# A change to a kernel

A Trainium2 kernel in raw Bass. Each change is traced through the code before it is run; then its result is given, and at the end why.

## The inputs

From the reference program:

~~~python
kernel_name = 'mk_vit_tower_cls_d1_tok_img768_r4_34ed23'
~~~

The reference program's inputs, by name, type and shape:

~~~text
x: float32 [16, 128, 128, 3]
cls_tok: float32 [1, 1, 192]
L0_tok_W: float32 [768, 192]
L0_tok_b: float32 [192]
L0_attn_Wq: float32 [12, 192, 16]
L0_attn_Wk: float32 [12, 192, 16]
L0_attn_Wv: float32 [12, 192, 16]
L0_attn_bq: float32 [12, 16]
L0_attn_bk: float32 [12, 16]
L0_attn_bv: float32 [12, 16]
L0_attn_Wo: float32 [192, 192]
L0_attn_bo: float32 [192]
L0_ffn_slot_params: float32 [192, 8, 4]
L0_ffn_scale: float32 []
L0_ffn_W_down: float32 [8, 192, 24]
L0_ffn_b_down: float32 [8, 24]
L0_ffn_W_up: float32 [8, 24, 192]
L0_ffn_b_up: float32 [8, 192]
~~~

## The kernel

This version passes the check below. Parts that the changes do not touch are left out, as marked.

~~~python
from contextlib import ExitStack
import concourse.bass as bass
from concourse import mybir
F32 = mybir.dt.float32
BF16 = mybir.dt.bfloat16
ALU = mybir.AluOpType
ACT = mybir.ActivationFunctionType
AX = mybir.AxisListType
B, NPATCH, D, PIX = 16, 64, 192, 768
HEADS, HD = 12, 16
TOK = NPATCH + 1
EXPERTS, SLOTS, HID = 8, 4, 24
NS = EXPERTS * SLOTS
PAIRS = B // 2
KC = 2
DC = D // KC
PC = PIX // 128
HC = HEADS // KC
HP = HEADS // 2
VW = 2 * HD + 2
QW = 32
NG = EXPERTS // 4
GROUPS = B // 4
EARLY_IMAGES = B - 4
ACT_HEADS = 3
SM_SCALE = HD ** -0.5
LN_EPS = 1e-5
L2_EPS = 1e-6
MASKED = -1e30
FIELDS_A = [("cls", D), ("btok", D), ("bo", D), ("bv", D), ("bq", KC), ("bk", KC), ("scale", 1)]
FIELDS_B = [("wq", KC * D), ("wk", KC * D), ("wv", KC * D)]
FIELDS_C = [("wo", KC * D), ("slots", KC * NS), ("wdown", KC * EXPERTS * QW), ("wup", NG * D), ("bdown", NG), ("bup", D)]
# ... lines 33 to 40 left out
def vit_tower_kernel(nc, xt, wtok, pack_a, pack_b, pack_c, out_tok, out_cls):
    with ExitStack() as ctx:
        def sb(name, shape, dt=F32):
            return ctx.enter_context(nc.sbuf_tensor(name, shape, dt))
        def sem(name):
            return ctx.enter_context(nc.semaphore(name))
        ident = sb("ident", [128, 128])
# ... lines 48 to 53 left out
        powers = sb("powers", [128, 3])
        halves = sb("halves", [DC, KC, SLOTS])
        wt = sb("wt", [128, PC, D])
# ... lines 57 to 78 left out
        xt_first = sb("xt_first", [128, PC, 128])
        xt_next = sb("xt_next", [128, PC, 128])
# ... lines 81 to 90 left out
        s_max = sb("s_max", [128, HEADS])
        s_sub = sb("s_sub", [128, HEADS, TOK])
        probs = sb("probs", [128, HEADS, NPATCH])
        probs_cls = sb("probs_cls", [128, HEADS])
        probs_t = sb("probs_t", [128, HP, 128])
        probs_cls_t = sb("probs_cls_t", [HEADS, 128])
# ... lines 97 to 99 left out
        ln2_bn = sb("ln2_bn", [128, 6])
        ln2_mv = sb("ln2_mv", [128, 2])
        ln2_s = sb("ln2_s", [128, 7])
        xn = sb("xn", [128, D])
        xn_t = sb("xn_t", [DC, KC, 129])
# ... lines 105 to 116 left out
        h_all = sb("h_all", [128, PAIRS, D])
# ... lines 118 to 129 left out
        cls_h = sb("cls_h", [64, D])
        c2_bn = sb("c2_bn", [64, 6])
        c2_mv = sb("c2_mv", [64, 2])
        c2_s = sb("c2_s", [64, 7])
        cls_xn = sb("cls_xn", [64, D])
        cls_xn_t = sb("cls_xn_t", [DC, KC, 64])
# ... lines 136 to 139 left out
        cc = sb("cc", [64, 4, NS])
        cls_comb_t = sb("cls_comb_t", [128, GROUPS, B])
        cls_out = sb("cls_out", [B, D])
        warm = sb("warm", [128, 1])
        bank = [ctx.enter_context(nc.psum_tensor(f"bank{i}", [128, 512], F32)) for i in (4, 5, 6, 7)]
        s_ps = ctx.enter_context(nc.psum_tensor("s_ps", [128, KC, 512], F32))
        pt_ps = ctx.enter_context(nc.psum_tensor("pt_ps", [128, 2, 512], F32))
        qx_ps, kl_ps, vm_ps, o_ps = bank
        cls_ps = pt_ps[:, 0, :]
        cls_end_ps = s_ps[:, 1, :]
        hid_ps = s_ps[:, 0, :]
        ys_bank = [s_ps[:, 1, :], pt_ps[:, 0, :], pt_ps[:, 1, :], s_ps[:, 0, :]]
        y_bank = [o_ps, pt_ps[:, 0, :], pt_ps[:, 1, :]]
        yc_ps = s_ps[:, 1, :]
        in_first, in_next, in_wt, in_a, in_b, in_c = (sem(n) for n in (
            "in_first", "in_next", "in_wt", "in_a", "in_b", "in_c"))
        const_a, hidden_zero, slot_step, cls_step = (sem(n) for n in ("const_a", "hidden_zero", "slot_step", "cls_step"))
        cls_values, cls_bo, cls_xn_col, slot_inv_ready = (sem(n) for n in (
            "cls_values", "cls_bo", "cls_xn_col", "slot_inv_ready"))
        (tok_done, ln1t_done, qk_done, v_done, s_done, pta_done, ptb_done, pv_done, ot_done, wo_done, xnt_done,
         ll_done, dc_done, xx_done) = (sem(n) for n in (
             "tok_done", "ln1t_done", "qk_done", "v_done", "s_done", "pta_done", "ptb_done", "pv_done", "ot_done",
# ... lines 162 to 173 left out
        hid_done, hid_ready, ys_done, ys_ready, y_done, y_ready, yc_done, yc_ready, out_sp, out_act = (sem(n) for n in (
            "hid_done", "hid_ready", "ys_done", "ys_ready", "y_done", "y_ready", "yc_done", "yc_ready",
            "out_sp", "out_act"))
        SLOT_STEPS = 10
        IDENT, POWERS, HEAD_MASK, CAUSAL, CLS_HEADS, SLOT_MASK, CONSTANTS = 2, 5, 8, 12, 15, 18, 23
        LN1_STEPS, LN2_STEPS = 5, 7
# ... lines 180 to 182 left out
        CLS = {name: i + 1 for i, name in enumerate(names)}
        def has(eng, s, n):
            if not isinstance(n, int) or n > 0:
                eng.wait_ge(s, n)
        def settled(eng):
            eng.sem_inc(passed, 1)
        def capped(n):
            return min(n, PAIRS) if isinstance(n, int) else n
        def all_slots(eng, run):
            def peeled(first, end):
                for t in range(first, end):
                    run(t, lambda k: 0 <= t + k < PAIRS)
            peeled(-2, 2)
            with eng.Fori(2, PAIRS - 2) as t:
                run(t, lambda k: True)
            peeled(PAIRS - 2, PAIRS - 1)
        block = ctx.enter_context(nc.Block())
        @block.sync
        def _(sp):
            sp.dma_start(wt[:, :, :], wtok).then_inc(in_wt, 16)
            sp.dma_start(xt_first[:, :, :], xt[0]).then_inc(in_first, 16)
            sp.dma_start(pb[:, :], pack_b).then_inc(in_b, 16)
            sp.dma_start(xt_next[:, :, :], xt[1]).then_inc(in_next, 16)
            sp.dma_start(pc[:, :], pack_c).then_inc(in_c, 16)
            with sp.Fori(2, PAIRS) as p:
                sp.wait_ge(tok_done, p)
                sp.dma_start(xt_next[:, :, :], xt[p]).then_inc(in_next, 16)
            for first, end in ((0, 3), (3, PAIRS - 2), (PAIRS - 1, PAIRS)):
                sp.wait_ge(y_ready, end)
                sp.dma_start(out_tok[:, first:end, :], h_all[:, first:end, :]).then_inc(out_sp, 16)
            sp.wait_ge(yc_ready, 1)
            sp.dma_start(out_cls, cls_out[:, :]).then_inc(out_sp, 16)
            sp.wait_ge(out_sp, 16 * 4)
        @block.gpsimd
        def _(pool):
# ... lines 218 to 248 left out
            def power(dst, src, exponents, step, n):
                pool.wait_ge(step, n)
                pool.tensor_tensor(dst, src, exponents, ALU.pow).then_inc(step, 1)
            def slot(t, there):
                early = isinstance(t, int)
                if early and t == -2:
                    power(c_rstd[:, 1:2], c_rstd[:, 0:1], powers[0:64, 0:1], cls_step, CLS["var_eps"])
                if early and t == -1:
                    power(slot_ss[:, :, :], slot_ss[:, :, :], halves[:, :, :], slot_step, 6)
                if there(-1):
                    power(ln2_s[:, 2:4], ln2_s[:, 0:2], powers[:, 1:3], ln2_step, LN2_STEPS * (t - 1) + 3)
                if there(2):
                    p = t + 2
                    power(ln1_rstd[:, 1:2], ln1_rstd[:, 0:1], powers[:, 0:1], ln1_step, LN1_STEPS * p + 3)
                    if early and p == 0:
                        pool.wait_ge(in_a, 16)
                    pool.wait_ge(h_ready, p + 1)
                    pool.tensor_tensor(h_all[:, p, :], h_tok[:, :], b_o, ALU.add).then_inc(hbo_ready, 1)
                if early and t == -1:
                    power(c2_s[:, 2:4], c2_s[:, 0:2], powers[0:64, 1:3], cls_step, CLS["norm2_3"])
                if there(-1):
                    p = t - 1
                    pool.wait_ge(disp_ready, p + 1)
                    has(pool, xx_done, p)
                    settled(pool)
                    pool.tensor_scalar(disp_cls[:, :], ident[0:64, 0:64], disp[:, 128:129], None,
                                       ALU.mult).then_inc(dcls_ready, 1)
# ... lines 276 to 279 left out
        def _(pe):
            mm, tr = pe.matmul, pe.transpose
            def two_transposes(dst, src, rows):
                for kc in range(KC):
                    last = tr(dst[0:DC, kc * rows:(kc + 1) * rows], src[0:rows, kc * DC:(kc + 1) * DC],
                              ident[0:rows, 0:rows])
                return last
            def two_chunks(dst, lhs, rhs, first=True):
                for kc in range(KC):
                    last = mm(dst, lhs(kc), rhs(kc), start=first and kc == 0, stop=kc == KC - 1)
                return last
            def cls_part(result):
                if result == "ln_turned":
                    pe.wait_ge(cls_step, CLS["ln"])
                    two_transposes(cls_ps, cls_ln, 64).then_inc(cls_step, 1)
                if result == "v_ps":
                    pe.wait_ge(in_b, 16)
                    pe.wait_ge(cls_step, CLS["ln_t"])
                    two_chunks(cls_ps[0:64, 0:D], lambda k: cls_ln_t[:, k, :], lambda k: w_v[:, k, :])\
                        .then_inc(cls_step, 1)
                if result == "v_turned":
                    pe.wait_ge(cls_step, CLS["v_heads"])
                    two_transposes(cls_ps, cls_v, 64).then_inc(cls_step, 1)
                if result == "wo_ps":
                    pe.wait_ge(in_c, 16)
                    pe.wait_ge(cls_step, CLS["v_t"])
                    two_chunks(cls_ps[0:64, 0:D], lambda k: cls_v_t[:, k, :], lambda k: w_o[:, k, :])\
                        .then_inc(cls_step, 1)
                if result == "xn_turned":
                    pe.wait_ge(cls_step, CLS["xn"])
                    two_transposes(cls_ps, cls_xn, 64).then_inc(cls_step, 1)
                if result == "logits":
                    two_chunks(cls_end_ps[0:64, 0:NS], lambda k: cls_xn_t[:, k, :], lambda k: slot_dirs[:, k, 0, :])\
                        .then_inc(cls_step, 1)
                if result == "comb_turned":
                    pe.wait_ge(cls_step, CLS["comb"])
                    tr(cls_end_ps[:, 0:64], cc[:, :, :].rearrange("p b s -> p (b s)"), ident[0:64, 0:64])\
                        .then_inc(cls_step, 1)
            def queries_and_keys(p):
                pe.wait_ge(ln1t_ready, p + 1)
                has(pe, combt_ready, p - 2)
                has(pe, dispt_ready, p - 2)
                has(pe, ctxt_ready, p - 1)
                for m in range(KC):
                    q_rhs = lambda k: ln1_t[:, k, :, 1:TOK]
                    k_rhs = lambda k: ln1_t[:, k, :, :]
                    two_chunks(qx_ps[0:DC, m * 128:(m + 1) * 128], lambda k: w_q[:, k, m * DC:(m + 1) * DC], q_rhs)
                    last = two_chunks(kl_ps[0:DC, m * 2 * TOK:(m + 1) * 2 * TOK],
                                      lambda k: w_k[:, k, m * DC:(m + 1) * DC], k_rhs)
                last.then_inc(qk_done, 1)
            def embedding(p, first=False):
                if first:
                    pe.wait_ge(in_wt, 16)
                    pe.wait_ge(in_first, 16)
                else:
                    pe.wait_ge(in_next, 16 * p)
                has(pe, slots_ready, p - 3)
                has(pe, v_ready, p - 1)
                x = xt_first if first else xt_next
                for c in range(PC):
                    last = mm(vm_ps[:, 0:D], x[:, c, :], wt[:, c, :], start=c == 0, stop=c == PC - 1)
                last.then_inc(tok_done, 1)
            def values(p):
                has(pe, h_ready, capped(p + 2))
                two_chunks(vm_ps[0:64, 0:D], lambda k: ln1_t[:, k, 0, 1:TOK], lambda k: w_v[:, k, :])
                two_chunks(vm_ps[64:128, 0:D], lambda k: ln1_t[:, k, 1, 1:TOK], lambda k: w_v[:, k, :])\
                    .then_inc(v_done, 1)
            def scores(p, m, early):
                if m == 0:
                    if early and p == 0:
                        pe.wait_ge(const_a, CAUSAL)
                    has(pe, ssub_ready, p)
                    pe.wait_ge(q_ready, p + 1)
                    pe.wait_ge(km_act_ready, p + 1)
                    pe.wait_ge(km_dve_ready, p + 1)
                dst = s_ps[:, m, 0:HC * TOK]
                mm(dst, ident_b[:, :], causal[:, :, :].rearrange("p h j -> p (h j)"), start=True, stop=False,
                   skip_group_check=True)
                for b in range(2):
                    last = mm(s_ps[64 * b:64 * b + 64, m, 0:HC * TOK], q_t[:, m, 64 * b:64 * b + 64],
                              k_heads[:, m, b, :, :].rearrange("d h j -> d (h j)"), start=False, stop=True,
                              skip_group_check=True)
                if m == KC - 1:
                    last.then_inc(s_done, 1)
            def turn_probs(p):
                pe.wait_ge(probs_ready, p + 1)
                has(pe, pta_ready, p)
                for i in range(4):
                    last = tr(pt_ps[:, 0, i * 128:(i + 1) * 128],
                              probs[:, 2 * i:2 * i + 2, :].rearrange("p h j -> p (h j)"), ident[:, :])
                last.then_inc(pta_done, 1)
                has(pe, ptb_ready, p)
                for i in range(4, HP):
                    tr(pt_ps[:, 1, (i - 4) * 128:(i - 3) * 128],
                       probs[:, 2 * i:2 * i + 2, :].rearrange("p h j -> p (h j)"), ident[:, :])
                tr(pt_ps[0:HEADS, 1, 256:384], probs_cls[:, :], ident[:, :]).then_inc(ptb_done, 1)
            def context(p, early):
                has(pe, h1_ready, p)
                pe.wait_ge(pta_ready, p + 1)
# ... lines 379 to 403 left out
            def turn_norm2(p):
                pe.wait_ge(ln2_step, LN2_STEPS * (p + 1))
                has(pe, q_ready, capped(p + 3))
                two_transposes(qx_ps, xn, 128).then_inc(xnt_done, 1)
            def logits(p, early):
                pe.wait_ge(xnt_ready, p + 1)
                has(pe, k_ready, capped(p + 3))
                if early and p == 0:
                    pe.wait_ge(cls_xn_col, 1)
                    pe.wait_ge(const_a, SLOT_MASK)
                    pe.wait_ge(slot_step, SLOT_STEPS)
                two_chunks(kl_ps[:, 0:NS], lambda k: xn_t[:, k, 0:128], lambda k: slot_dirs[:, k, 0, :])
                mm(kl_ps[0:64, 64:64 + 129], ident_b[0:64, 0:64], slot_mask[:, :], start=True, stop=False)
                two_chunks(kl_ps[0:64, 64:64 + 129],
                           lambda k: slot_dirs[:, k, :, :].rearrange("p b s -> p (b s)"),
                           lambda k: xn_t[:, k, :], first=False).then_inc(ll_done, 1)
            def turn_weights(p):
                pe.wait_ge(disp_ready, p + 1)
                pe.wait_ge(comb_ready, p + 1)
                settled(pe)
                tr(qx_ps[:, 128:256], comb[:, :, :, :].rearrange("p c b s -> p (c b s)"), ident[:, :])
                tr(qx_ps[:, 0:64], disp[:, 0:128], ident[0:64, 0:64]).then_inc(dc_done, 1)
            def slot_inputs(p):
                pe.wait_ge(dispt_ready, p + 1)
                pe.wait_ge(dcls_ready, p + 1)
                has(pe, v_ready, capped(p + 3))
                for kc in range(KC):
                    mm(vm_ps[0:DC, kc * 64:(kc + 1) * 64], xn[:, kc * DC:(kc + 1) * DC], disp_t[:, :],
                       start=True, stop=False)
                    last = mm(vm_ps[0:DC, kc * 64:(kc + 1) * 64], cls_xn[:, kc * DC:(kc + 1) * DC],
                              disp_cls[:, :], start=False, stop=True)
                last.then_inc(xx_done, 1)
            def slot(t, there):
                early = isinstance(t, int)
                if there(1):
                    queries_and_keys(t + 1)
                if early and t == -1:
                    cls_part("v_turned")
                if there(2):
                    embedding(t + 2, early and t == -2)
                if early and t == -2:
                    pe.wait_ge(const_a, IDENT)
                    cls_part("ln_turned")
                    cls_part("v_ps")
                if early and t == -1:
                    cls_part("wo_ps")
                if early and t == 0:
                    cls_part("xn_turned")
                if there(-1):
                    turn_norm2(t - 1)
                if there(0):
                    if early and t == 0:
                        pe.wait_ge(cls_xn_col, 1)
                    turn_probs(t)
                if there(-1):
                    logits(t - 1, early)
                if there(0):
                    context(t, early)
                if there(1):
                    values(t + 1)
                    scores(t + 1, 0, early)
                if there(-1):
                    turn_weights(t - 1)
                if there(0):
                    turn_context(t)
# ... lines 469 to 476 left out
            def hidden_units(images):
                for n in range(EXPERTS):
                    g, j = divmod(n, 4)
                    at = g * 64 + images.start * SLOTS
                    last = two_chunks(hid_ps[32 * j:32 * j + 32, at:at + len(images) * SLOTS],
                                      lambda k: w_down[:, k, n, :],
                                      lambda k: slots_t[:, k, images.start:images.stop, n * SLOTS:(n + 1) * SLOTS])
                last.then_inc(hid_done, 1)
# ... lines 485 to 499 left out
            def cls_outputs(c):
                pe.wait_ge(ys_ready, c + 1)
                last = mm(yc_ps[0:B, 0:D], cls_comb_t[:, c, :], y_slots[:, c, :], start=c == 0, stop=c == GROUPS - 1)
                if c == GROUPS - 1:
                    last.then_inc(yc_done, 1)
            all_slots(pe, slot)
            pe.wait_ge(ssub_ready, PAIRS)
            pe.wait_ge(slots_ready, EARLY_IMAGES // 2)
            hidden_units(range(0, EARLY_IMAGES))
            cls_part("logits")
# ... lines 510 to 519 left out
            pe.wait_ge(cls_step, CLS["comb_t"])
            for c in range(GROUPS - 1):
                slot_outputs(c)
            turn_norm2(PAIRS - 1)
            for p in range(2):
                token_outputs(p)
            logits(PAIRS - 1, True)
# ... lines 527 to 538 left out
            cls_outputs(GROUPS - 1)
        @block.vector
        def _(dve):
            dve.memset(v_pairs[:, :, :, :], 0.0).then_inc(slot_step, 1)
            dve.memset(comb[:, :, :, :], 0.0).then_inc(slot_step, 1)
            dve.memset(hidden[:, :, :, :, :], 0.0).then_inc(hidden_zero, 1)
            dve.wait_ge(slot_step, 2)
            dve.memset(v_pairs[0:64, :, :, 2 * HD:2 * HD + 1], 1.0).then_inc(slot_step, 1)
# ... lines 547 to 557 left out
            def cls_value():
                dve.wait_ge(cls_step, CLS["v_ps"])
                dve.tensor_tensor(cls_v[:, :], cls_ps[0:64, 0:D], b_v[0:64], ALU.add).then_inc(cls_step, 1)
                dve.wait_ge(cls_step, CLS["v"])
                dve.tensor_copy(cls_v_heads[:, :, 0:2 * HD], cls_v[0:HEADS].rearrange("h (p w) -> h p w", p=HP))\
                   .then_inc(cls_step, 1)
                dve.wait_ge(cls_step, CLS["v_heads"])
                dve.wait_ge(const_a, CLS_HEADS)
                dve.tensor_tensor(cls_v_heads[:, :, 0:2 * HD], cls_v_heads[:, :, 0:2 * HD],
                                  cls_head_mask[:, :, 0:2 * HD], ALU.mult)
                dve.tensor_copy(cls_v_heads[:, :, 2 * HD:VW], cls_head_mask[:, :, 2 * HD:VW])\
                   .then_inc(cls_values, 1)
            def norm2(bn, mv, s, src, dst, step, base):
                settled(dve)
                dve.bn_stats(bn[:, :], src).then_inc(step, 1)
                dve.wait_ge(step, base + 1)
                settled(dve)
                dve.bn_aggr(mv[:, :], bn[:, :]).then_inc(step, 1)
                dve.wait_ge(step, base + 2)
                dve.tensor_scalar(s[:, 0:1], mv[:, 1:2], LN_EPS, None, ALU.add)
                dve.tensor_scalar(s[:, 1:2], mv[:, 1:2], float(D), None, ALU.mult).then_inc(step, 1)
                dve.wait_ge(step, base + 4)
                dve.tensor_scalar(s[:, 4:5], s[:, 2:3], L2_EPS, s[:, 3:4], ALU.mult, ALU.add).then_inc(step, 1)
                dve.wait_ge(step, base + 5)
                dve.reciprocal(s[:, 5:6], s[:, 4:5]).then_inc(step, 1)
                dve.wait_ge(step, base + 6)
                dve.tensor_scalar(dst, src, mv[:, 0:1], s[:, 5:6], ALU.subtract, ALU.mult).then_inc(step, 1)
            def cls_output():
                dve.wait_ge(cls_step, CLS["wo_ps"])
                dve.tensor_tensor(cls_h[:, :], cls_ps[0:64, 0:D], b_o[0:64], ALU.add).then_inc(cls_bo, 1)
                dve.wait_ge(cls_bo, 1)
                dve.tensor_tensor(cls_h[:, :], cls_h[:, :], cls_in[0:64], ALU.add).then_inc(cls_step, 1)
                dve.wait_ge(cls_step, CLS["h"])
                norm2(c2_bn, c2_mv, c2_s, cls_h[:, :], cls_xn[:, :], cls_step, CLS["h"])
            def cls_largest_logit():
                dve.wait_ge(cls_step, CLS["logits"])
                dve.tensor_reduce(cc_max[:, :], cls_end_ps[0:64, 0:NS], AX.X, ALU.max, negate=True)\
                   .then_inc(cls_step, 1)
# ... lines 596 to 626 left out
                            slot_inv[:, k, :].unsqueeze(1).to_broadcast([DC, EXPERTS, SLOTS]), ALU.mult)
                last.then_inc(slot_step, 1)
            def largest_scores(p):
                dve.wait_ge(s_done, p + 1)
                src = s_ps[:, :, 0:HC * TOK].rearrange("p m (h j) -> p m h j", j=TOK)
                dve.tensor_reduce(s_max[:, :].rearrange("p (m h) -> p m h", m=KC), src, AX.X, ALU.max)\
                   .then_inc(smax_ready, 1)
                dve.wait_ge(smax_ready, p + 1)
                has(dve, probs_ready, p)
                for m in range(KC):
                    last = dve.tensor_tensor(
                        s_sub[:, m * HC:(m + 1) * HC, :], src[:, m],
                        s_max[:, m * HC:(m + 1) * HC].unsqueeze(2).to_broadcast([128, HC, TOK]), ALU.subtract)
                last.then_inc(ssub_ready, 1)
            def residual_and_norm2(p):
                dve.wait_ge(wo_done, p + 1)
                dve.wait_ge(hbo_ready, p + 1)
                dve.tensor_tensor(h_all[:, p, :], o_ps[:, 0:D], h_all[:, p, :], ALU.add).then_inc(h1_ready, 1)
                dve.wait_ge(h1_ready, p + 1)
                has(dve, xx_done, p)
                norm2(ln2_bn, ln2_mv, ln2_s, h_all[:, p, :], xn[:, :], ln2_step, LN2_STEPS * p)
            def spread_keys(p, early):
                dve.wait_ge(k_ready, p + 1)
                has(dve, s_done, p)
                if early and p == 0:
                    dve.wait_ge(const_a, HEAD_MASK)
                for h in range(ACT_HEADS, HC):
                    last = dve.tensor_scalar(k_heads[:, :, :, h, :],
                                             k_t[:, :, :].rearrange("d m (b j) -> d m b j", j=TOK),
                                             head_mask[:, h:h + 1], None, ALU.mult)
                last.then_inc(km_dve_ready, 1)
            def norm1_statistics(p):
                dve.wait_ge(tok_done, p + 1)
                has(dve, hbo_ready, p)
                has(dve, ln1_step, LN1_STEPS * p)
                dve.tensor_tensor(h_tok[:, :], vm_ps[:, 0:D], b_tok, ALU.add).then_inc(h_ready, 1)
                dve.wait_ge(h_ready, p + 1)
                dve.bn_stats(ln1_bn[:, :], h_tok[:, :]).then_inc(ln1_step, 1)
                dve.wait_ge(ln1_step, LN1_STEPS * p + 1)
                settled(dve)
                dve.bn_aggr(ln1_mv[:, :], ln1_bn[:, :]).then_inc(ln1_step, 1)
                dve.wait_ge(ln1_step, LN1_STEPS * p + 2)
                dve.tensor_scalar(ln1_rstd[:, 0:1], ln1_mv[:, 1:2], LN_EPS, None, ALU.add).then_inc(ln1_step, 1)
# ... lines 670 to 674 left out
            def largest_logits(p):
                dve.wait_ge(ll_done, p + 1)
                has(dve, cexp_ready, p)
                has(dve, dexp_ready, p)
                dve.tensor_reduce(c_max[:, :], kl_ps[:, 0:NS], AX.X, ALU.max, negate=True).then_inc(cmax_ready, 1)
                dve.tensor_reduce(d_max[:, :], kl_ps[0:64, 64:64 + 129], AX.X, ALU.max, negate=True)\
                   .then_inc(dmax_ready, 1)
# ... lines 682 to 718 left out
            def slot(t, there):
                early = isinstance(t, int)
                if early and t == -2:
                    cls_norm()
                if there(0):
                    largest_scores(t)
                if there(-1):
                    residual_and_norm2(t - 1)
                if there(1):
                    spread_keys(t + 1, early)
                if there(2):
                    norm1_statistics(t + 2)
                if there(-1):
                    largest_logits(t - 1)
                if there(2):
                    norm1(t + 2)
                if early and t == -2:
                    cls_value()
                    slot_directions()
                if early and t == -1:
                    cls_output()
                if there(-1):
                    routing_weights(t - 1)
                if there(0):
                    normalise_context(t)
                if there(1):
                    spread_values(t + 1)
# ... lines 746 to 775 left out
            dve.tensor_tensor(cls_out[:, :], yc_ps[0:B, 0:D], cls_h[0:B, :], ALU.add).then_inc(yc_ready, 1)
        @block.scalar
        def _(act):
            act.dma_start(pa[:, :], pack_a).then_inc(in_a, 16)
            def halves_of(ps, n):
                return ps[0:DC, 0:2 * n].rearrange("p (k r) -> p k r", k=KC)
            def exponentials(p):
                act.wait_ge(ssub_ready, p + 1)
                has(act, ptb_done, p)
                act.activation(probs[:, :, :], s_sub[:, :, 1:TOK], ACT.Exp, scale=SM_SCALE)
                act.activation(probs_cls[:, :], s_sub[:, :, 0], ACT.Exp, scale=SM_SCALE).then_inc(probs_ready, 1)
            def queries(p):
                act.wait_ge(qk_done, p + 1)
                has(act, s_done, p)
                for m in range(KC):
                    last = act.activation(q_t[:, m, :], qx_ps[0:DC, m * 128:(m + 1) * 128], ACT.Identity,
                                          bias=b_q[0:DC, m:m + 1])
                last.then_inc(q_ready, 1)
# ... lines 794 to 807 left out
            def turned_norm2(p):
                act.wait_ge(xnt_done, p + 1)
                has(act, ll_done, p)
                act.activation(xn_t[:, :, 0:128], halves_of(qx_ps, 128), ACT.Copy).then_inc(xnt_ready, 1)
            def turned_probs(p):
                act.wait_ge(pta_done, p + 1)
                has(act, pv_done, p)
                act.activation(probs_t[:, 0:4, :], pt_ps[:, 0, :].rearrange("p (i q) -> p i q", i=4),
                               ACT.Copy).then_inc(pta_ready, 1)
                act.wait_ge(ptb_done, p + 1)
                act.activation(probs_t[:, 4:HP, :], pt_ps[:, 1, 0:256].rearrange("p (i q) -> p i q", i=2), ACT.Copy)
                act.activation(probs_cls_t[:, :], pt_ps[0:HEADS, 1, 256:384], ACT.Copy).then_inc(ptb_ready, 1)
            def routing(p):
                act.wait_ge(cmax_ready, p + 1)
                act.wait_ge(dmax_ready, p + 1)
                has(act, comb_ready, p)
                act.activation(c_exp[:, :], kl_ps[:, 0:NS], ACT.Exp, bias=c_max[:, 0:1],
                               accum_out=c_sum[:, 0:1]).then_inc(cexp_ready, 1)
                has(act, disp_ready, p)
                act.activation(d_exp[:, :], kl_ps[0:64, 64:64 + 129], ACT.Exp, bias=d_max[:, 0:1],
                               accum_out=d_sum[:, 0:1]).then_inc(dexp_ready, 1)
            def turned_weights(p):
                act.wait_ge(dc_done, p + 1)
                has(act, xx_done, p)
                act.activation(disp_t[:, :], qx_ps[:, 0:64], ACT.Copy).then_inc(dispt_ready, 1)
                act.activation(comb_t[:, p, :], qx_ps[:, 128:256], ACT.Copy).then_inc(combt_ready, 1)
            def turned_context(p):
                act.wait_ge(ot_done, p + 1)
                has(act, wo_done, p)
                act.activation(ctx_t[:, :, :], halves_of(kl_ps, 128), ACT.Copy).then_inc(ctxt_ready, 1)
# ... lines 838 to 845 left out
            def slot_inputs(p):
                act.wait_ge(xx_done, p + 1)
                act.activation(slots_t[:, :, bass.ds(2 * p, 2), :].rearrange("d k b s -> d k (b s)"),
                               halves_of(vm_ps, 64), ACT.Copy).then_inc(slots_ready, 1)
            def slot(t, there):
# ... lines 851 to 860 left out
                if early and t == -1:
                    act.wait_ge(cls_step, CLS["v_turned"])
                    act.activation(cls_v_t[:, :, :], halves_of(cls_ps, 64), ACT.Copy).then_inc(cls_step, 1)
                if early and t == 0:
                    act.wait_ge(cls_step, CLS["xn_turned"])
                    act.activation(cls_xn_t[:, :, :], halves_of(cls_ps, 64), ACT.Copy).then_inc(cls_step, 1)
                    act.activation(xn_t[:, :, 128:129], halves_of(cls_ps, 64)[:, :, 0:1], ACT.Copy)\
                       .then_inc(cls_xn_col, 1)
                if there(-1):
                    turned_norm2(t - 1)
                if there(0):
                    turned_probs(t)
                if there(-1):
                    routing(t - 1)
                    turned_weights(t - 1)
                if there(0):
                    turned_context(t)
                if there(2):
                    turned_norm1(t + 2)
                if there(-1):
                    slot_inputs(t - 1)
            def hidden_units(images):
                for n in range(EXPERTS):
                    g, j = divmod(n, 4)
                    rows = slice(32 * j, 32 * j + 32)
                    at = g * 64 + images.start * SLOTS
                    act.activation(hidden[rows, g, images.start:images.stop, n, :],
                                   hid_ps[rows, at:at + len(images) * SLOTS].rearrange("p (b s) -> p b s", s=SLOTS),
                                   ACT.Gelu, bias=b_down[rows, g:g + 1]).then_inc(hid_ready, 1)
# ... lines 890 to 893 left out
            act.wait_ge(cls_step, CLS["max"])
            act.activation(cc_exp[:, :], cls_end_ps[0:64, 0:NS], ACT.Exp, bias=cc_max[:, 0:1],
                           accum_out=cc_sum[:, 0:1]).then_inc(cls_step, 1)
            routing(PAIRS - 2)
            turned_context(PAIRS - 1)
            turned_weights(PAIRS - 2)
            slot_inputs(PAIRS - 2)
            act.wait_ge(hid_done, 1)
            act.wait_ge(hidden_zero, 1)
            hidden_units(range(0, EARLY_IMAGES))
            turned_norm2(PAIRS - 1)
            routing(PAIRS - 1)
            turned_weights(PAIRS - 1)
            slot_inputs(PAIRS - 1)
            act.wait_ge(hid_done, 2)
            hidden_units(range(EARLY_IMAGES, B))
            act.wait_ge(y_ready, PAIRS - 1)
# ... lines 911 to 920 left out
def kernel(**inputs):
# ... lines 922 to 928 left out
    wt = a["tok_W"].reshape(PC, 128, D).transpose(1, 0, 2)
# ... lines 930 to 953 left out
    for name, v in (("xt", x), ("wtok", wt), ("pack_a", pack_a), ("pack_b", pack_b), ("pack_c", pack_c)):
        arrays[name] = np.ascontiguousarray(v)
        args.append(nc.dram_tensor(name, arrays[name].shape, F32, kind="ExternalInput").ap())
    args.append(nc.dram_tensor("out_tok", (128, PAIRS, D), F32, kind="ExternalOutput").ap())
    args.append(nc.dram_tensor("out_cls", (B, D), F32, kind="ExternalOutput").ap())
# ... lines 959 to 965 left out
~~~

## The check

Each version is built for the chip and then run in the instruction-level simulator with its race detector on. The run must end, and the outputs must be finite and agree with the reference within bounds. A version can fail by a data race, a semaphore race, a deadlock, NaN or inf, wrong values, a read of memory that it has not written, or a refusal by the build. The simulator fills memory that was never written with NaN and refuses most reads of bytes that still belong to an earlier tile. The race detector takes semaphore waits and drains, with what follows from them, as order. Queue order serves between TensorE's matmuls and transposes, except in the row-tile case below; on another engine it does not order a compute instruction's write after an earlier compute instruction's read, whatever the distance. It also counts as data races, when nothing orders them, two engines on one PSUM bank and 32-partition quadrant, reads included; two matmuls from different row tiles of one tiling mode into one bank and quadrant; and two Pool instructions in which different Q7 cores both read or both write the same 16 partitions, the cores being counted from each operand's start partition. A wait on an engine's compute instruction covers its earlier compute instructions. Most reads of SBUF or PSUM bytes last written under another tensor's name are refused, padding included.

## Change 1, to the kernel above

~~~diff
--- before.py
+++ after.py
@@ -17,6 +17,7 @@
 PC = PIX // 128
 HC = HEADS // KC
 HP = HEADS // 2
+HPC = HP // KC
 VW = 2 * HD + 2
 QW = 32
 NG = EXPERTS // 4
@@ -140,7 +141,8 @@
         cc = sb("cc", [64, 4, NS])
         cls_comb_t = sb("cls_comb_t", [128, GROUPS, B])
         cls_out = sb("cls_out", [B, D])
-        warm = sb("warm", [128, 1])
+        idle = sb("idle", [128, 2 * 128], BF16)
+        table = sb("table", [128, 1])
         bank = [ctx.enter_context(nc.psum_tensor(f"bank{i}", [128, 512], F32)) for i in (4, 5, 6, 7)]
         s_ps = ctx.enter_context(nc.psum_tensor("s_ps", [128, KC, 512], F32))
         pt_ps = ctx.enter_context(nc.psum_tensor("pt_ps", [128, 2, 512], F32))
@@ -151,11 +153,11 @@
         ys_bank = [s_ps[:, 1, :], pt_ps[:, 0, :], pt_ps[:, 1, :], s_ps[:, 0, :]]
         y_bank = [o_ps, pt_ps[:, 0, :], pt_ps[:, 1, :]]
         yc_ps = s_ps[:, 1, :]
-        in_first, in_next, in_wt, in_a, in_b, in_c = (sem(n) for n in (
-            "in_first", "in_next", "in_wt", "in_a", "in_b", "in_c"))
+        in_next, in_a, in_b, in_c = (sem(n) for n in ("in_next", "in_a", "in_b", "in_c"))
+        in_first, in_wt = [sem("in_first_0"), sem("in_first_1")], [sem("in_wt_0"), sem("in_wt_1")]
         const_a, hidden_zero, slot_step, cls_step = (sem(n) for n in ("const_a", "hidden_zero", "slot_step", "cls_step"))
-        cls_values, cls_bo, cls_xn_col, slot_inv_ready = (sem(n) for n in (
-            "cls_values", "cls_bo", "cls_xn_col", "slot_inv_ready"))
+        idle_ready, cls_values, cls_bo, cls_xn_col, slot_inv_ready = (sem(n) for n in (
+            "idle_ready", "cls_values", "cls_bo", "cls_xn_col", "slot_inv_ready"))
         (tok_done, ln1t_done, qk_done, v_done, s_done, pta_done, ptb_done, pv_done, ot_done, wo_done, xnt_done,
          ll_done, dc_done, xx_done) = (sem(n) for n in (
              "tok_done", "ln1t_done", "qk_done", "v_done", "s_done", "pta_done", "ptb_done", "pv_done", "ot_done",
@@ -196,13 +198,14 @@
             with eng.Fori(2, PAIRS - 2) as t:
                 run(t, lambda k: True)
             peeled(PAIRS - 2, PAIRS - 1)
+        PC_PARTS = [slice(0, 2), slice(2, PC)]
         block = ctx.enter_context(nc.Block())
         @block.sync
         def _(sp):
-            sp.dma_start(wt[:, :, :], wtok).then_inc(in_wt, 16)
-            sp.dma_start(xt_first[:, :, :], xt[0]).then_inc(in_first, 16)
+            for i, part in enumerate(PC_PARTS):
+                sp.dma_start(wt[:, part, :], wtok[:, part, :]).then_inc(in_wt[i], 16)
+            sp.dma_start(xt_next[:, :, :], xt[1]).then_inc(in_next, 16)
             sp.dma_start(pb[:, :], pack_b).then_inc(in_b, 16)
-            sp.dma_start(xt_next[:, :, :], xt[1]).then_inc(in_next, 16)
             sp.dma_start(pc[:, :], pack_c).then_inc(in_c, 16)
             with sp.Fori(2, PAIRS) as p:
                 sp.wait_ge(tok_done, p)
@@ -255,6 +258,8 @@
                     power(c_rstd[:, 1:2], c_rstd[:, 0:1], powers[0:64, 0:1], cls_step, CLS["var_eps"])
                 if early and t == -1:
                     power(slot_ss[:, :, :], slot_ss[:, :, :], halves[:, :, :], slot_step, 6)
+                if early and t == 0:
+                    power(c2_s[:, 2:4], c2_s[:, 0:2], powers[0:64, 1:3], cls_step, CLS["norm2_3"])
                 if there(-1):
                     power(ln2_s[:, 2:4], ln2_s[:, 0:2], powers[:, 1:3], ln2_step, LN2_STEPS * (t - 1) + 3)
                 if there(2):
@@ -264,8 +269,6 @@
                         pool.wait_ge(in_a, 16)
                     pool.wait_ge(h_ready, p + 1)
                     pool.tensor_tensor(h_all[:, p, :], h_tok[:, :], b_o, ALU.add).then_inc(hbo_ready, 1)
-                if early and t == -1:
-                    power(c2_s[:, 2:4], c2_s[:, 0:2], powers[0:64, 1:3], cls_step, CLS["norm2_3"])
                 if there(-1):
                     p = t - 1
                     pool.wait_ge(disp_ready, p + 1)
@@ -307,7 +310,8 @@
                         .then_inc(cls_step, 1)
                 if result == "xn_turned":
                     pe.wait_ge(cls_step, CLS["xn"])
-                    two_transposes(cls_ps, cls_xn, 64).then_inc(cls_step, 1)
+                    pe.wait_ge(q_ready, 2)
+                    two_transposes(qx_ps, cls_xn, 64).then_inc(cls_step, 1)
                 if result == "logits":
                     two_chunks(cls_end_ps[0:64, 0:NS], lambda k: cls_xn_t[:, k, :], lambda k: slot_dirs[:, k, 0, :])\
                         .then_inc(cls_step, 1)
@@ -328,15 +332,18 @@
                                       lambda k: w_k[:, k, m * DC:(m + 1) * DC], k_rhs)
                 last.then_inc(qk_done, 1)
             def embedding(p, first=False):
-                if first:
-                    pe.wait_ge(in_wt, 16)
-                    pe.wait_ge(in_first, 16)
-                else:
+                if not first:
                     pe.wait_ge(in_next, 16 * p)
                 has(pe, slots_ready, p - 3)
+                if isinstance(p, int):
+                    has(pe, h_ready, p)
                 has(pe, v_ready, p - 1)
                 x = xt_first if first else xt_next
                 for c in range(PC):
+                    for i, part in enumerate(PC_PARTS):
+                        if first and c == part.start:
+                            pe.wait_ge(in_wt[i], 16)
+                            pe.wait_ge(in_first[i], 16)
                     last = mm(vm_ps[:, 0:D], x[:, c, :], wt[:, c, :], start=c == 0, stop=c == PC - 1)
                 last.then_inc(tok_done, 1)
             def values(p):
@@ -348,10 +355,10 @@
                 if m == 0:
                     if early and p == 0:
                         pe.wait_ge(const_a, CAUSAL)
-                    has(pe, ssub_ready, p)
                     pe.wait_ge(q_ready, p + 1)
                     pe.wait_ge(km_act_ready, p + 1)
                     pe.wait_ge(km_dve_ready, p + 1)
+                has(pe, ssub_ready, KC * (p - 1) + m + 1)
                 dst = s_ps[:, m, 0:HC * TOK]
                 mm(dst, ident_b[:, :], causal[:, :, :].rearrange("p h j -> p (h j)"), start=True, stop=False,
                    skip_group_check=True)
@@ -359,20 +366,18 @@
                     last = mm(s_ps[64 * b:64 * b + 64, m, 0:HC * TOK], q_t[:, m, 64 * b:64 * b + 64],
                               k_heads[:, m, b, :, :].rearrange("d h j -> d (h j)"), start=False, stop=True,
                               skip_group_check=True)
-                if m == KC - 1:
-                    last.then_inc(s_done, 1)
+                last.then_inc(s_done, 1)
             def turn_probs(p):
-                pe.wait_ge(probs_ready, p + 1)
-                has(pe, pta_ready, p)
-                for i in range(4):
-                    last = tr(pt_ps[:, 0, i * 128:(i + 1) * 128],
-                              probs[:, 2 * i:2 * i + 2, :].rearrange("p h j -> p (h j)"), ident[:, :])
-                last.then_inc(pta_done, 1)
-                has(pe, ptb_ready, p)
-                for i in range(4, HP):
-                    tr(pt_ps[:, 1, (i - 4) * 128:(i - 3) * 128],
-                       probs[:, 2 * i:2 * i + 2, :].rearrange("p h j -> p (h j)"), ident[:, :])
-                tr(pt_ps[0:HEADS, 1, 256:384], probs_cls[:, :], ident[:, :]).then_inc(ptb_done, 1)
+                for m, (turned, copied) in enumerate(((pta_done, pta_ready), (ptb_done, ptb_ready))):
+                    pe.wait_ge(probs_ready, KC * p + m + 1)
+                    has(pe, copied, p)
+                    for i in range(HPC):
+                        h = m * HC + 2 * i
+                        last = tr(pt_ps[:, m, i * 128:(i + 1) * 128],
+                                  probs[:, h:h + 2, :].rearrange("p h j -> p (h j)"), ident[:, :])
+                    if m == KC - 1:
+                        last = tr(pt_ps[0:HEADS, m, HPC * 128:(HPC + 1) * 128], probs_cls[:, :], ident[:, :])
+                    last.then_inc(turned, 1)
             def context(p, early):
                 has(pe, h1_ready, p)
                 pe.wait_ge(pta_ready, p + 1)
@@ -435,25 +440,24 @@
                 last.then_inc(xx_done, 1)
             def slot(t, there):
                 early = isinstance(t, int)
+                if early and t == 1:
+                    pe.wait_ge(cls_xn_col, 1)
                 if there(1):
                     queries_and_keys(t + 1)
                 if early and t == -1:
                     cls_part("v_turned")
-                if there(2):
+                if there(2) and not (early and t == -1):
                     embedding(t + 2, early and t == -2)
                 if early and t == -2:
                     pe.wait_ge(const_a, IDENT)
                     cls_part("ln_turned")
+                    embedding(1)
                     cls_part("v_ps")
                 if early and t == -1:
                     cls_part("wo_ps")
-                if early and t == 0:
-                    cls_part("xn_turned")
                 if there(-1):
                     turn_norm2(t - 1)
                 if there(0):
-                    if early and t == 0:
-                        pe.wait_ge(cls_xn_col, 1)
                     turn_probs(t)
                 if there(-1):
                     logits(t - 1, early)
@@ -462,6 +466,8 @@
                 if there(1):
                     values(t + 1)
                     scores(t + 1, 0, early)
+                if early and t == 0:
+                    cls_part("xn_turned")
                 if there(-1):
                     turn_weights(t - 1)
                 if there(0):
@@ -503,7 +509,7 @@
                 if c == GROUPS - 1:
                     last.then_inc(yc_done, 1)
             all_slots(pe, slot)
-            pe.wait_ge(ssub_ready, PAIRS)
+            pe.wait_ge(ssub_ready, KC * PAIRS)
             pe.wait_ge(slots_ready, EARLY_IMAGES // 2)
             hidden_units(range(0, EARLY_IMAGES))
             cls_part("logits")
@@ -539,6 +545,8 @@
             cls_outputs(GROUPS - 1)
         @block.vector
         def _(dve):
+            dve.memset(table[:, :], 0.0)
+            dve.memset(idle[:, :], 0.0).then_inc(idle_ready, 1)
             dve.memset(v_pairs[:, :, :, :], 0.0).then_inc(slot_step, 1)
             dve.memset(comb[:, :, :, :], 0.0).then_inc(slot_step, 1)
             dve.memset(hidden[:, :, :, :, :], 0.0).then_inc(hidden_zero, 1)
@@ -567,7 +575,7 @@
                                   cls_head_mask[:, :, 0:2 * HD], ALU.mult)
                 dve.tensor_copy(cls_v_heads[:, :, 2 * HD:VW], cls_head_mask[:, :, 2 * HD:VW])\
                    .then_inc(cls_values, 1)
-            def norm2(bn, mv, s, src, dst, step, base):
+            def norm2_variance(bn, mv, s, src, step, base):
                 settled(dve)
                 dve.bn_stats(bn[:, :], src).then_inc(step, 1)
                 dve.wait_ge(step, base + 1)
@@ -576,6 +584,7 @@
                 dve.wait_ge(step, base + 2)
                 dve.tensor_scalar(s[:, 0:1], mv[:, 1:2], LN_EPS, None, ALU.add)
                 dve.tensor_scalar(s[:, 1:2], mv[:, 1:2], float(D), None, ALU.mult).then_inc(step, 1)
+            def norm2_scaled(mv, s, src, dst, step, base):
                 dve.wait_ge(step, base + 4)
                 dve.tensor_scalar(s[:, 4:5], s[:, 2:3], L2_EPS, s[:, 3:4], ALU.mult, ALU.add).then_inc(step, 1)
                 dve.wait_ge(step, base + 5)
@@ -588,7 +597,9 @@
                 dve.wait_ge(cls_bo, 1)
                 dve.tensor_tensor(cls_h[:, :], cls_h[:, :], cls_in[0:64], ALU.add).then_inc(cls_step, 1)
                 dve.wait_ge(cls_step, CLS["h"])
-                norm2(c2_bn, c2_mv, c2_s, cls_h[:, :], cls_xn[:, :], cls_step, CLS["h"])
+                norm2_variance(c2_bn, c2_mv, c2_s, cls_h[:, :], cls_step, CLS["h"])
+            def cls_norm2():
+                norm2_scaled(c2_mv, c2_s, cls_h[:, :], cls_xn[:, :], cls_step, CLS["h"])
             def cls_largest_logit():
                 dve.wait_ge(cls_step, CLS["logits"])
                 dve.tensor_reduce(cc_max[:, :], cls_end_ps[0:64, 0:NS], AX.X, ALU.max, negate=True)\
@@ -627,27 +638,28 @@
                             slot_inv[:, k, :].unsqueeze(1).to_broadcast([DC, EXPERTS, SLOTS]), ALU.mult)
                 last.then_inc(slot_step, 1)
             def largest_scores(p):
-                dve.wait_ge(s_done, p + 1)
                 src = s_ps[:, :, 0:HC * TOK].rearrange("p m (h j) -> p m h j", j=TOK)
-                dve.tensor_reduce(s_max[:, :].rearrange("p (m h) -> p m h", m=KC), src, AX.X, ALU.max)\
-                   .then_inc(smax_ready, 1)
-                dve.wait_ge(smax_ready, p + 1)
-                has(dve, probs_ready, p)
                 for m in range(KC):
-                    last = dve.tensor_tensor(
+                    dve.wait_ge(s_done, KC * p + m + 1)
+                    dve.tensor_reduce(s_max[:, m * HC:(m + 1) * HC], src[:, m], AX.X, ALU.max).then_inc(smax_ready, 1)
+                for m in range(KC):
+                    dve.wait_ge(smax_ready, KC * p + m + 1)
+                    has(dve, probs_ready, KC * (p - 1) + m + 1)
+                    dve.tensor_tensor(
                         s_sub[:, m * HC:(m + 1) * HC, :], src[:, m],
-                        s_max[:, m * HC:(m + 1) * HC].unsqueeze(2).to_broadcast([128, HC, TOK]), ALU.subtract)
-                last.then_inc(ssub_ready, 1)
+                        s_max[:, m * HC:(m + 1) * HC].unsqueeze(2).to_broadcast([128, HC, TOK]), ALU.subtract)\
+                       .then_inc(ssub_ready, 1)
             def residual_and_norm2(p):
                 dve.wait_ge(wo_done, p + 1)
                 dve.wait_ge(hbo_ready, p + 1)
                 dve.tensor_tensor(h_all[:, p, :], o_ps[:, 0:D], h_all[:, p, :], ALU.add).then_inc(h1_ready, 1)
                 dve.wait_ge(h1_ready, p + 1)
                 has(dve, xx_done, p)
-                norm2(ln2_bn, ln2_mv, ln2_s, h_all[:, p, :], xn[:, :], ln2_step, LN2_STEPS * p)
+                norm2_variance(ln2_bn, ln2_mv, ln2_s, h_all[:, p, :], ln2_step, LN2_STEPS * p)
+                norm2_scaled(ln2_mv, ln2_s, h_all[:, p, :], xn[:, :], ln2_step, LN2_STEPS * p)
             def spread_keys(p, early):
                 dve.wait_ge(k_ready, p + 1)
-                has(dve, s_done, p)
+                has(dve, s_done, KC * p)
                 if early and p == 0:
                     dve.wait_ge(const_a, HEAD_MASK)
                 for h in range(ACT_HEADS, HC):
@@ -724,10 +736,14 @@
                     largest_scores(t)
                 if there(-1):
                     residual_and_norm2(t - 1)
+                if early and t == 0:
+                    cls_output()
                 if there(1):
                     spread_keys(t + 1, early)
                 if there(2):
                     norm1_statistics(t + 2)
+                if early and t == 0:
+                    cls_norm2()
                 if there(-1):
                     largest_logits(t - 1)
                 if there(2):
@@ -735,8 +751,6 @@
                 if early and t == -2:
                     cls_value()
                     slot_directions()
-                if early and t == -1:
-                    cls_output()
                 if there(-1):
                     routing_weights(t - 1)
                 if there(0):
@@ -776,17 +790,26 @@
             dve.tensor_tensor(cls_out[:, :], yc_ps[0:B, 0:D], cls_h[0:B, :], ALU.add).then_inc(yc_ready, 1)
         @block.scalar
         def _(act):
+            for i, part in enumerate(PC_PARTS):
+                act.dma_start(xt_first[:, part, :], xt[0, :, part, :]).then_inc(in_first[i], 16)
             act.dma_start(pa[:, :], pack_a).then_inc(in_a, 16)
+            def load_table(function):
+                act.wait_ge(idle_ready, 1)
+                act.activation(table[:, :], table[:, :], function)
             def halves_of(ps, n):
                 return ps[0:DC, 0:2 * n].rearrange("p (k r) -> p k r", k=KC)
             def exponentials(p):
-                act.wait_ge(ssub_ready, p + 1)
                 has(act, ptb_done, p)
-                act.activation(probs[:, :, :], s_sub[:, :, 1:TOK], ACT.Exp, scale=SM_SCALE)
-                act.activation(probs_cls[:, :], s_sub[:, :, 0], ACT.Exp, scale=SM_SCALE).then_inc(probs_ready, 1)
+                for m in range(KC):
+                    heads = slice(m * HC, (m + 1) * HC)
+                    act.wait_ge(ssub_ready, KC * p + m + 1)
+                    last = act.activation(probs[:, heads, :], s_sub[:, heads, 1:TOK], ACT.Exp, scale=SM_SCALE)
+                    if m == KC - 1:
+                        last = act.activation(probs_cls[:, :], s_sub[:, :, 0], ACT.Exp, scale=SM_SCALE)
+                    last.then_inc(probs_ready, 1)
             def queries(p):
                 act.wait_ge(qk_done, p + 1)
-                has(act, s_done, p)
+                has(act, s_done, KC * p)
                 for m in range(KC):
                     last = act.activation(q_t[:, m, :], qx_ps[0:DC, m * 128:(m + 1) * 128], ACT.Identity,
                                           bias=b_q[0:DC, m:m + 1])
@@ -812,11 +835,11 @@
             def turned_probs(p):
                 act.wait_ge(pta_done, p + 1)
                 has(act, pv_done, p)
-                act.activation(probs_t[:, 0:4, :], pt_ps[:, 0, :].rearrange("p (i q) -> p i q", i=4),
-                               ACT.Copy).then_inc(pta_ready, 1)
+                turned = pt_ps[:, :, 0:HPC * 128].rearrange("p m (i q) -> p m i q", i=HPC)
+                act.activation(probs_t[:, 0:HPC, :], turned[:, 0], ACT.Copy).then_inc(pta_ready, 1)
                 act.wait_ge(ptb_done, p + 1)
-                act.activation(probs_t[:, 4:HP, :], pt_ps[:, 1, 0:256].rearrange("p (i q) -> p i q", i=2), ACT.Copy)
-                act.activation(probs_cls_t[:, :], pt_ps[0:HEADS, 1, 256:384], ACT.Copy).then_inc(ptb_ready, 1)
+                act.activation(probs_cls_t[:, :], pt_ps[0:HEADS, 1, HPC * 128:(HPC + 1) * 128], ACT.Copy)
+                act.activation(probs_t[:, HPC:HP, :], turned[:, 1], ACT.Copy).then_inc(ptb_ready, 1)
             def routing(p):
                 act.wait_ge(cmax_ready, p + 1)
                 act.wait_ge(dmax_ready, p + 1)
@@ -861,11 +884,6 @@
                 if early and t == -1:
                     act.wait_ge(cls_step, CLS["v_turned"])
                     act.activation(cls_v_t[:, :, :], halves_of(cls_ps, 64), ACT.Copy).then_inc(cls_step, 1)
-                if early and t == 0:
-                    act.wait_ge(cls_step, CLS["xn_turned"])
-                    act.activation(cls_xn_t[:, :, :], halves_of(cls_ps, 64), ACT.Copy).then_inc(cls_step, 1)
-                    act.activation(xn_t[:, :, 128:129], halves_of(cls_ps, 64)[:, :, 0:1], ACT.Copy)\
-                       .then_inc(cls_xn_col, 1)
                 if there(-1):
                     turned_norm2(t - 1)
                 if there(0):
@@ -873,6 +891,11 @@
                 if there(-1):
                     routing(t - 1)
                     turned_weights(t - 1)
+                if early and t == 0:
+                    act.wait_ge(cls_step, CLS["xn_turned"])
+                    act.activation(cls_xn_t[:, :, :], halves_of(qx_ps, 64), ACT.Copy).then_inc(cls_step, 1)
+                    act.activation(xn_t[:, :, 128:129], halves_of(qx_ps, 64)[:, :, 0:1], ACT.Copy)\
+                       .then_inc(cls_xn_col, 1)
                 if there(0):
                     turned_context(t)
                 if there(2):
@@ -894,15 +917,17 @@
             act.wait_ge(cls_step, CLS["max"])
             act.activation(cc_exp[:, :], cls_end_ps[0:64, 0:NS], ACT.Exp, bias=cc_max[:, 0:1],
                            accum_out=cc_sum[:, 0:1]).then_inc(cls_step, 1)
+            act.wait_ge(hid_done, 1)
+            act.wait_ge(hidden_zero, 1)
+            hidden_units(range(0, EARLY_IMAGES))
+            load_table(ACT.Exp)
             routing(PAIRS - 2)
             turned_context(PAIRS - 1)
             turned_weights(PAIRS - 2)
             slot_inputs(PAIRS - 2)
-            act.wait_ge(hid_done, 1)
-            act.wait_ge(hidden_zero, 1)
-            hidden_units(range(0, EARLY_IMAGES))
             turned_norm2(PAIRS - 1)
             routing(PAIRS - 1)
+            load_table(ACT.Gelu)
             turned_weights(PAIRS - 1)
             slot_inputs(PAIRS - 1)
             act.wait_ge(hid_done, 2)
~~~

### Trace

1. The diff, hunk by hunk.
- `HPC = HP // KC` = 3. `warm` goes; `idle` (512 bytes per partition) and `table` [128,1] come.
- `in_first` and `in_wt` become pairs; `idle_ready` is added; `PC_PARTS` is 0:2 and 2:6.
- Sync loads `wt` in two parts and `xt_next` before `pb`; `xt_first` moves to scalar.
- Pool: the `c2_s` power moves from t=-1 to the head of t=0.
- PE `xn_turned` writes `qx_ps` instead of `cls_ps`, waits `q_ready` 2, and moves after `scores(1, 0)`.
- `embedding` gains `h_ready`; `embedding(1)` moves to t=-2.
- `scores`, `largest_scores`, `exponentials`, `turn_probs` and `turned_probs` count by half: `s_done`, `ssub_ready`, `smax_ready` and `probs_ready` rise by 2 per pair.
- PE drops the `cls_xn_col` wait before `turn_probs(0)` and waits it at the head of t=1.
- DVE: memsets are added; `norm2` is split; `cls_output` moves from t=-1 to t=0 after `largest_scores(0)`; `cls_norm2` follows `norm1_statistics(2)`.
- ACT: the `cls_xn_t` copies read `qx_ps`, later in t=0; tail `hidden_units` comes earlier; `load_table` is added.

2. Inputs. `embedding(0)` waits `in_wt[0]` and `in_first[0]` at c=0, and the [1] pair at c=2. Each semaphore has one DMA, so 16 means landed. `xt_next` for p=2 waits `tok_done` 2, so embedding(1) has read its data, and `embedding(1)` waits `in_next` 16. These loads are covered.

3. `vm_ps` at t=-2. Embedding 0 writes it, DVE `norm1_statistics(0)` reads it and raises `h_ready` to 1. `embedding(1)` waits `h_ready` 1 through `has(pe, h_ready, p)`. On DVE that read precedes `cls_value`, which needs `v_ps`, so PE waiting before `v_ps` makes no cycle. `values(0)` waits `h_ready` 2. Closed.

4. Score counts. Pair 0: `s_done` 1, 2; reduces wait 1 and 2; subtracts wait `smax_ready` 1 and 2, and give `ssub_ready` 1, 2. `scores(1, 0)` waits `ssub_ready` KC*0+0+1 = 1, bank half 0 read; m=1 waits 2. Pair 7 ends at 16, matching `KC * PAIRS`. Middle pair 3, m=0: reduce waits `s_done` 7 and subtract `probs_ready` 5. The counts agree.

5. Does the m=0 subtract of pair 1 overwrite `s_sub[:, 0:6, 0]` while the `probs_cls` exponential of pair 0 reads it? It waits only `probs_ready` 1, and the cls read reports under 2. But its reduce waited `s_done` 3, raised after PE ran `turn_probs(0)`, whose m=1 half waited `probs_ready` 2. That chain orders the read before the write.

6. `turn_probs` banks: m=0 uses 3*128 = 384 columns of `pt_ps[:, 0]`, m=1 uses 384 plus 128, inside 512. ACT copies `probs_t[:, 0:3]` after `pta_done` and `3:6` after `ptb_done`. How the rest of `context` divides its reads between `pta_ready` and `ptb_ready` is left out, as is `keys`' wait; no guess is made.

7. Removed wait before `turn_probs(0)`. What did `cls_xn_col` 1 protect? `cls_ps = pt_ps[:, 0, :]`. PE writes `wo_ps` into `cls_ps[0:64, 0:D]` at t=-1. The reader is DVE `dve.tensor_tensor(cls_h[:, :], cls_ps[0:64, 0:D], b_o[0:64], ALU.add)` in `cls_output`. Previously PE could reach `turn_probs(0)` only after xn was turned and copied, which implied this read. Now only `probs_ready` 1 stands there (`copied` with p=0 is no wait).

8. Where is the read now? DVE t=0 runs `largest_scores(0)`: two reduces, two subtracts, each raising `ssub_ready`; then `cls_output`. ACT `exponentials(0)` starts on `ssub_ready` 1, raising `probs_ready` to 1. PE then issues `tr(pt_ps[:, 0, 0:128], ...)`. None of these steps needs `cls_output`, which sits behind them in the DVE queue.

9. Could another PE wait before `turn_probs(0)` order it? At t=0: `queries_and_keys(1)` waits `ln1t_ready` 2 and context counts of zero or below, `combt` and `dispt` being negative; `embedding(2)` waits `in_next` 32, `h_ready` 2 and `v_ready` 1. `h_ready` 2 comes from `norm1_statistics(1)` at DVE t=-1, before `cls_output`; `v_ready` 1 belongs to `spread_values(0)`, also called at t=-1. The turned norm 1 of pair 1 also comes from t=-1 work. `turn_norm2` does not run. `cls_step` for xn is waited only after `scores(1, 0)`; `cls_xn_col` at t=1. Part of ACT's `slot` is left out, but no printed wait in the chain reaches `CLS["h"]` or `cls_bo`.

10. So the transposes write partitions 0:128, columns 0:384 of the bank whose partitions 0:64, columns 0:192 DVE reads, unordered. This is both a write after read on the same bytes and a two-engine access to one bank and quadrant, which the Trainium skill's PSUM page says raises a collision rather than stalling. If the transpose lands first, `cls_h` also takes probabilities instead of the projection.

11. `qx_ps` under `xn_turned`: `q_ready` 2 means ACT read both halves of pair 1's queries; the next writer, `queries_and_keys(2)`, follows `cls_xn_col` 1. Closed.

12. Deadlock at t=0? Pool waits `norm2_3` first; DVE reaches it after `largest_scores(0)`. `cls_norm2` follows `norm1_statistics(2)`, which needs `tok_done` 3, issued earlier on PE. Pool's ln1 power for pair 2 follows. ACT copies after `turned_probs(0)`, and PE `xn_turned` needs nothing ACT issues later. No cycle.

13. Tail. ACT `hidden_units` waits `hid_done` 1; PE needs `slots_ready` 6 and `ssub_ready` 16, neither from the deferred `routing(6)`. `table` is written by DVE before `idle_ready`. The Gelu load rereads what the Exp load wrote: between them `routing(7)` waits `cmax_ready` 8, which waited `cexp_ready` 7, raised by ACT after the Exp load. Ordered.

14. Weighing: the only fault followed to its end is the read of `wo_ps` in `cls_ps` against `turn_probs(0)`. It holds on every schedule as a missing order and is met in slot 0, before wrong values can be compared. The forecast is a data race.

Verdict before the run: it fails with a data race (chance of passing: 6 in 100).

### Result

The version failed with a data race.

~~~text
PsumBankConflict: PSUM bank conflict (core 0): PE WRITE(pt_ps) and the earlier DVE READ(pt_ps) both use PSUM bank 6, partitions 0-31, and nothing orders them: the earlier instruction is DVE instruction #46 and engine PE is only synchronized with DVE instructions through #44.
Prior Instruction I-931 : DVE TensorTensor wait:S[cls_step]>=13 out=[dt.float32@cls_h_set:[[192, 64], [1, 192]]] in=[dt.float32@pt_ps_set:[[1024, 64], [1, 192]], dt.float32@pa_set+384:[[773, 64], [1, 192]]] op=AluOpType.add  update:S[cls_bo]++1
Current Instruction I-300 :  PE Matmult wait:S[probs_ready]>=1 out=[dt.float32@pt_ps_set:[[1024, 128], [1, 128]]] in=[dt.float32@ident_set:[[128, 128], [1, 128]], dt.float32@probs_set:[[768, 128], [1, 128]]] start_tensor_calc=True stop_tensor_calc=True is_transpose=True tile_size=(128, 128) tile_position=(0, 0) 
~~~

## Trying a fix

Steps 7 to 10 found this. DVE #46 is the `cls_h` add waiting `cls_step` 13; the transpose I-300 has only `probs_ready` 1, covering DVE through #44. The repair must order that transpose after the add, which raises `cls_bo`; no later read uses `cls_ps`.

~~~diff
--- before.py
+++ after.py
@@ -459,4 +459,6 @@
                     turn_norm2(t - 1)
                 if there(0):
+                    if early and t == 0:
+                        pe.wait_ge(cls_bo, 1)
                     turn_probs(t)
                 if there(-1):
~~~

`cls_bo` reaches 1 only when DVE has read `wo_ps`, so the transposes of pair 0 follow it. The add needs `largest_scores(0)` and `wo_ps`, both fed by PE work issued before the new wait, so no cycle appears. The remaining risk is the left-out part of `context`: its split between `pta_ready` and `ptb_ready` may still assume four transposes in the first half. That is the main doubt. Chance of passing: 85 in 100.

The patched version failed with a data race.

~~~text
PsumBankConflict: PSUM bank conflict (core 0): PE WRITE(bank4) and the earlier Activation READ(bank4) both use PSUM bank 0, partitions 0-31, and nothing orders them: the earlier instruction is Activation instruction #187 and engine PE is only synchronized with Activation instructions through #186. Two engines may not access one 2048-byte PSUM bank within the same 32-partition quadrant at the same time, reads included and whether or not their bytes overlap (here partitions 0-127 on Activation and 0-95 on PE): the bank is one single-ported RAM per partition and the hardware does not arbitrate. On trn2 the NEFF runs to completion and NRT reports TRAINIUM_NC_ERROR_TYPE_PSUM_COLLISION (NRT_EXEC_COMPLETED_WITH_ERR, code 1004), a colliding read can return corrupted data and a colliding Activation or DVE write is mostly dropped; measured for every pairing of a PE write, an Activation read or write and a DVE read or write in one block, clean across quadrants and across banks. Order the two with a semaphore wait, or put them on different banks. (neuron-cc's scheduler fences such pairs, in a pa
~~~

### A second try, on top of the first

The `pt_ps` fault is gone; a second, independent one that it hid shows on `bank4`, which is `qx_ps`. The ACT read over partitions 0-127 fits the `comb_t` copy in `turned_weights(6)`; the PE write over 0-95 fits tail `turn_norm2(7)`. Its `ln2_step` 56 follows `xx_done` 7, whose matmuls waited `dispt_ready` 7, the copy just before: hence #186 against #187. The message is cut and prints no instructions, so this match is likely, not shown. Before the change, ACT raised `hid_ready` after `turned_weights(6)`, so `slot_outputs` likely ordered both copies; the earlier `hidden_units` removed that. Earlier slots have the `combt_ready` wait in `queries_and_keys`, which the tail does not call. PE needs `combt_ready` 7 before `turn_norm2(7)`; this place also covers the `token_outputs` that follow.

~~~diff
--- before.py
+++ after.py
@@ -529,4 +529,5 @@
             for c in range(GROUPS - 1):
                 slot_outputs(c)
+            pe.wait_ge(combt_ready, PAIRS - 1)
             turn_norm2(PAIRS - 1)
             for p in range(2):
~~~

`combt_ready` 7 is raised right after `dispt_ready` 7 with no wait between, and `turn_norm2(7)` already depends on the latter, so no cycle is added. The next `vm_ps` and `kl_ps` writers wait `dispt_ready` 8 and `xnt_ready` 8, both behind ACT's pair 6 reads. What remains is another order that the moved `hidden_units` used to supply to left-out tail lines. Chance of passing: 84 in 100.

The patched version passed the check.

The pass bears out both waits: the first run removed the `pt_ps` message, the second the `bank4` one. The patched version was not run on a chip. Each wait names the reader's own increment, so the patch cures both faults. It gives up only running the first transposes before `cls_output`'s first add, and the tail's turn before the `comb_t` copy. That `slot_outputs` formerly ordered that copy rests on left-out lines.

## Why change 1 failed

The deciding rule is the check's: two engines on one PSUM bank and 32-partition quadrant need an order, reads included. Before the change, the early `xn_turned` and the `cls_xn_col` wait stood in front of `turn_probs(0)`. Together they implied that the read of `wo_ps` had finished.

The second fault falls under the same rule. An increment does not order what its engine does after it, so moving `hidden_units` ahead of `turned_weights(PAIRS - 2)` took that copy out from behind `hid_ready`.

A chip has the same missing orders. The Trainium skill's PSUM page says a TensorE write meeting a VectorE or ScalarE read in one bank and quadrant raises `PSUM_COLLISION` and can spoil the read. In slot 0 a transpose that lands first replaces the projection. Whether the timing hits this is not run.

The trace in hindsight. Steps 7 to 10 decided the first failure, and their chain holds.

Step 13 stopped short. It checked what the moved `hidden_units` waits for, and not what its `hid_ready` had covered for others. That was a second race, hidden by the first, which the run of the first try showed. Step 14 therefore followed one fault where there were two.

Steps 6 and 9 leaned on left-out lines in `context` and ACT's `slot`. The first message settles step 9's doubt. The pass of the patched version, in the simulator only, settles the doubt about `context` in step 6 and bears out step 12's finding of no cycle.

To carry over. When a wait is dropped or a PSUM read is moved later, list every reader of that bank and quadrant that the old wait covered transitively, and see that some chain of waits or drains still puts each before the next TensorE write there. Do the same when work on one engine is reordered around an increment that others rely on.
